# A change to a kernel

A Trainium2 kernel in raw Bass. Each change is traced through the code before it is run; then its result is given, and at the end why.

## The inputs

From the reference program:

~~~python
kernel_name = 'mk_sandwich_d1_jaxref_r4_fd27de'
_drawn_inputs = setup_inputs
def setup_inputs(seed: int=0):
    np.random.seed(seed)
    _w = jnp.asarray
    def _L0_attn_setup():
        import jax, jax.numpy as jnp
        import numpy as np
        key = jax.random.key(seed)
        k1, k2, k3 = jax.random.split(key, 3)
        B, L, D = (8, 1024, 256)
        s = 1.0 / np.sqrt(D)
        return {'x': jax.random.normal(k1, (B, L, D), dtype=jnp.float32), 'Wg': jax.random.normal(k2, (D, D), dtype=jnp.float32) * s, 'bg': jnp.zeros((D,), dtype=jnp.float32), 'Wo': jax.random.normal(k3, (D, D), dtype=jnp.float32) * s, 'bo': jnp.zeros((D,), dtype=jnp.float32)}
    _L0_attn_in = _L0_attn_setup()
    def _L0_ffn_setup():
        import jax, jax.numpy as jnp
        import numpy as np
        E = 8
        C = 320
        D = 256
        H = 1024
        B, S = (4, 512)
        key = jax.random.key(seed)
        ks = jax.random.split(key, 12)
        sc = 0.02
        return {'input': jax.random.normal(ks[0], (B, S, D), jnp.float32), 'router_w': jax.random.normal(ks[1], (D, E), jnp.float32) * sc, 'router_b': jnp.zeros((E,), jnp.float32), 'w1': jax.random.normal(ks[2], (E, D, H), jnp.float32) * sc, 'b1': jnp.zeros((E, H), jnp.float32), 'w2': jax.random.normal(ks[3], (E, H, D), jnp.float32) * sc, 'b2': jnp.zeros((E, D), jnp.float32), 'ow1': jax.random.normal(ks[4], (D, H), jnp.float32) * sc, 'ob1': jnp.zeros((H,), jnp.float32), 'ow2': jax.random.normal(ks[5], (H, D), jnp.float32) * sc, 'ob2': jnp.zeros((D,), jnp.float32)}
    _L0_ffn_in = _L0_ffn_setup()
    _d = {'L0_attn_x': _L0_attn_in['x'], 'L0_attn_Wg': _L0_attn_in['Wg'], 'L0_attn_bg': _L0_attn_in['bg'], 'L0_attn_Wo': _L0_attn_in['Wo'], 'L0_attn_bo': _L0_attn_in['bo'], 'L0_ffn_router_w': _L0_ffn_in['router_w'], 'L0_ffn_router_b': _L0_ffn_in['router_b'], 'L0_ffn_w1': _L0_ffn_in['w1'], 'L0_ffn_b1': _L0_ffn_in['b1'], 'L0_ffn_w2': _L0_ffn_in['w2'], 'L0_ffn_b2': _L0_ffn_in['b2'], 'L0_ffn_ow1': _L0_ffn_in['ow1'], 'L0_ffn_ob1': _L0_ffn_in['ob1'], 'L0_ffn_ow2': _L0_ffn_in['ow2'], 'L0_ffn_ob2': _L0_ffn_in['ob2']}
    _x0 = _d['L0_attn_x']
    _d['L0_attn_x'] = jax.random.normal(jax.random.fold_in(jax.random.key(seed), 1), (16, 1024, 256), dtype=_x0.dtype)
    del _x0
    return _d
def setup_inputs(seed=0):
    import zlib
    import numpy as np
    out = dict(_drawn_inputs(seed))
    spreads = {'L0_attn_bg': (0.0, 0.1),
     'L0_attn_bo': (0.0, 0.1),
     'L0_ffn_router_b': (0.0, 0.1),
     'L0_ffn_b1': (0.0, 0.1),
     'L0_ffn_b2': (0.0, 0.1),
     'L0_ffn_ob1': (0.0, 0.1),
     'L0_ffn_ob2': (0.0, 0.1)}
    factors = {}
    for name, (base, spread) in spreads.items():
        noise = np.random.default_rng([zlib.crc32(name.encode()), seed]).standard_normal(out[name].shape)
        drawn = base * np.exp(spread * noise) if base else spread * noise
        out[name] = jnp.asarray(drawn.astype(out[name].dtype))
    for name, factor in factors.items():
        out[name] = (out[name] * factor).astype(out[name].dtype)
    return out
~~~

## The kernel

This version passes the check below. Parts that the changes do not touch are left out, as marked.

~~~python
from contextlib import ExitStack
import concourse.bass as bass
from concourse import mybir
ALU = mybir.AluOpType
ACT = mybir.ActivationFunctionType
F32 = mybir.dt.float32
F32R = mybir.dt.float32r
BF16 = mybir.dt.bfloat16
I32 = mybir.dt.int32
AX_X = mybir.AxisListType.X
P = 128
D = 256
DC = D // P
H = 1024
HC = H // P
E = 8
C = 320
TG = 4
GT = TG * P
ROW = D + 3
PITCH = 260
# ... lines 22 to 27 stand in the diff
def grp(i, u, k):
    return i + (u + k) // 2, (u + k) % 2
def cnt(g, n, k):
    return g[0] * (2 * n) + (g[1] * n + k)
def landed(g, n=1):
# ... lines 33 to 38 stand in the diff
    B, L, _ = x.shape
    N = B * L
    NG = N // GT
    assert L == 2 * GT and Wg.shape == (D, D) and w1.shape == (E, D, H)
    out_rows = out.rearrange("b l d -> (b l) d")
    with ExitStack() as ctx:
        def sb(name, shape, dt=F32):
            return ctx.enter_context(nc.sbuf_tensor(name, shape, dt))
        def sem(name):
            return ctx.enter_context(nc.semaphore(name))
        def sems(name):
            return [sem(f"{name}{v}") for v in range(2)]
        xbuf = nc.dram_tensor("xbuf", [E * C, ROW], F32).ap()
        st = [sb(f"st{k}", [P, TG, 6]) for k in range(4)]
        stage = sb("stage", [P, 2, 2048])
        WgT = [sb(f"WgT_{p}", [P, DC, D], F32R) for p in ("hi", "lo")]
        WoT = [sb(f"WoT_{p}", [P, DC, D], F32R) for p in ("hi", "lo")]
        W1 = [[sb(f"W1_{p}{v}", [P, DC, H], F32R) for p in ("hi", "lo")] for v in range(2)]
        W2 = [[sb(f"W2_{p}{v}", [P, HC, D], F32R) for p in ("hi", "lo")] for v in range(2)]
        bias_rows = sb("bias_rows", [P, P])
        biasT = sb("biasT", [P, P])
        bo_b = sb("bo_b", [P, D])
        ob2_b = sb("ob2_b", [P, D])
        b2_b = sb("b2_b", [P, E, D])
# ... lines 63 to 67 left out
        xin = [sb(f"xin{v}", [P, TG, D]) for v in range(2)]
        xe = [xin[v][:].rearrange("p t d -> p (t d)")[:, 0:ET * PITCH].rearrange("p (t d) -> p t d", d=PITCH)
              for v in range(2)]
        tok = sb("tok", [P, TG, D])
# ... lines 72 to 77 left out
        hst_lo = sb("hst_lo", [P, DC, GT], F32R)
        att = sb("att", [P, TG, D])
        tok2 = sb("tok2", [P, TG, D])
        xfT_hi = sb("xfT_hi", [P, DC, GT], F32R)
        xfT_lo = sb("xfT_lo", [P, DC, GT], F32R)
        hid = [sb(f"hid{v}", [P, GT]) for v in range(2)]
        hid_hi = [sb(f"hid_hi{r}", [P, GT], F32R) for r in range(4)]
        hid_lo = [sb(f"hid_lo{r}", [P, GT], F32R) for r in range(4)]
        late = [W1[0][p][:].rearrange("p c h -> p (c h)") for p in range(2)]
        def hid_of(j, p, tail=False):
# ... lines 88 to 94 stand in the diff
            return buf[:].rearrange("p t d -> p (t d)").rearrange("p (c n) -> p c n", c=DC)
        W_raw = [outt[n][:, DC:2 * DC, :] for n in range(2)]
        xn_raw = [by_feature(ysb), by_feature(tok2)]
        xf_raw = by_feature(ysb)
        x1 = [sb(f"x1_{v}", [P, TG, PITCH]) for v in range(2)]
        rw = sb("rw", [P, DC, 2 * E], F32R)
        rw_raw = sb("rw_raw", [P, DC, 2 * E])
        neg_bg = sb("neg_bg", [P, DC])
        rb_b = sb("rb_b", [P, E])
        first = sb("first", [P, E])
# ... lines 105 to 112 left out
        rstd = {k: sb(f"rstd{k}", [P, TG]) for k in (0, 1, 3)}
        nmr = {k: sb(f"nmr{k}", [P, TG]) for k in (0, 1, 3)}
# ... lines 115 to 126 left out
        psT = ctx.enter_context(nc.psum_tensor("psT", [P, DC, GT], F32))
# ... lines 128 to 130 left out
        psA_t = psA[:].rearrange("p a (t d) -> p (a t) d", d=D)
        psY_t = psY[:].rearrange("p a (t d) -> p (a t) d", d=D)
        last_sum = (psY_t[:, 0, :], psA_t[:, 0, :], psY_t[:, 2, :])
        logitsT = psT[0:2 * E, 0, :]
        logits = psT[:, 1, 0:P].rearrange("p (t e) -> p t e", t=TG)
        ranks = psA[:, 1, 0:TG * E].rearrange("p (t e) -> p t e", t=TG)
        s_x_in = sems("s_x_in")
# ... lines 138 to 155 left out
        s_rw_hi = sem("s_rw_hi")
        s_rw_lo = sem("s_rw_lo")
        s_ow_hi = sem("s_ow_hi")
        s_ow_lo = sem("s_ow_lo")
        s_biasT = sem("s_biasT")
        s_st = [sem(f"s_st{k}") for k in range(4)]
        s_ag = [sem(f"s_ag{k}") for k in range(4)]
        s_ve = [sem(f"s_ve{k}") for k in range(4)]
        s_rs = [sem(f"s_rs{k}") for k in range(4)]
        s_nm = [sem(f"s_nm{k}") for k in range(4)]
# ... lines 166 to 171 stand in the diff
        s_keep = sem("s_keep")
        s_ngx = sem("s_ngx")
        s_scan = sem("s_scan")
        s_h_hi = sem("s_h_hi")
        s_h_lo = sem("s_h_lo")
        s_wo = sem("s_wo")
        s_att = sem("s_att")
        s_u = sem("s_u")
        s_x1 = sem("s_x1")
        s_tok2 = sem("s_tok2")
# ... lines 182 to 194 left out
        s_scat = sems("s_scat")
# ... lines 196 to 203 left out
        s_st_out = sems("s_st_out")
        s_we = [sems(f"s_we{m}_") for m in (1, 2)]
        s_we_hi = sem("s_we_hi")
        s_we_lo = sem("s_we_lo")
        s_xe = sems("s_xe")
        s_oidx = sem("s_oidx")
        s_pre = sem("s_pre")
        s_fin = sems("s_fin")
# ... lines 212 to 215 left out
        def stage_w1():
            return stage[:, 0, :].rearrange("p (c h) -> p c h", c=DC)
        def stage_w2():
            return stage[:, 1, :].rearrange("p (c d) -> p c d", c=HC)
        @block.sync
        def _(sp):
            def load(g):
                i, v = g
                sp.dma_start(xin[v][:], x[i, v * GT:(v + 1) * GT, :].rearrange("(t p) d -> p t d", p=P))\
                    .then_inc(s_x_in[v], 16)
# ... lines 226 to 237 left out
            for dst, src in ((bo_b[:], bo), (ob2_b[:], ob2), (rb_b[:], router_b)):
                sp.dma_start(dst, src.partition_broadcast(P)).then_inc(s_w["bcast"], 16)
# ... lines 240 to 247 left out
            def load_w1(e):
                i, v = e
                sp.dma_start(stage_w1(), w1[i * 2 + v].rearrange("(c p) h -> p c h", p=P)).then_inc(s_we[0][v], 16)
            def load_w2(e):
                i, v = e
                sp.dma_start(stage_w2(), w2[i * 2 + v].rearrange("(c p) d -> p c d", p=P)).then_inc(s_we[1][v], 16)
            def store(g):
                i, v = g
                t0 = sure(g)
                sp.wait_ge(s_out, cnt(g, 1, 1))
# ... lines 258 to 295 stand in the diff
                rows = xbuf.rearrange("(e c) w -> e c w", c=C)[ei]
                full = (C // P) * P
                sp.dma_start(xe[v][:, 0:C // P, 0:ROW], rows[0:full].rearrange("(t p) c -> p t c", p=P))\
                    .then_inc(s_xe[v], 16)
                sp.dma_start(xe[v][0:C - full, C // P, 0:ROW], rows[full:C]).then_inc(s_xe[v], 16)
            sp.wait_ge(s_we_hi, 4)
            sp.wait_ge(s_we_lo, 4)
            load_w1((0, 1))
            for v in range(2):
                sp.wait_ge(s_scat[v], landed((NG // 2 - 1, 0), TG))
# ... lines 306 to 309 left out
            load_w2((0, 1))
            def estep(i, u):
# ... lines 312 to 316 left out
                load_w1(far)
# ... lines 318 to 321 left out
                load_w2(far)
            for u in range(2):
                estep(0, u)
            with sp.Fori(1, E // 2 - 1) as i:
# ... lines 326 to 328 left out
        def _(pool):
# ... lines 330 to 339 left out
            pool.memset(zrow[:, D:D + 1], NOWHERE)
            pool.iota(first[:], pattern=[[-1, E]], base=E, channel_multiplier=0, allow_small_or_imprecise_dtypes=True)
            pool.iota(row0[:], pattern=[[C, E]], base=-1, channel_multiplier=0, allow_small_or_imprecise_dtypes=True)
            pool.iota(id_int[:], pattern=[[GT, 2], [P, TG]], base=0, channel_multiplier=1).then_inc(s_const, 1)
            pool.wait_ge(s_const, 1)
            for v in range(2):
                pool.tensor_copy(x1[v][:, :, D:D + 1], id_int[:, v, :].unsqueeze(2)).then_inc(s_id, 1)
            def deviation(k, g, n, extra=0, t0=0):
                pool.wait_ge(s_ve[k], cnt(g, 1, 1) + extra)
                pool.tensor_tensor(rstd[k][:, t0:n], veps[k][:, t0:n], mhalf[:, t0:n], ALU.pow).then_inc(s_rs[k], 1)
                pool.wait_ge(s_rs[k], cnt(g, 1, 1) + extra)
                pool.tensor_tensor(nmr[k][:, t0:n], nmean[k][:, t0:n], rstd[k][:, t0:n], ALU.mult).then_inc(s_nm[k], 1)
            def norm0(g):
# ... lines 353 to 362 stand in the diff
                i, v = g
                pool.wait_ge(s_nm[2], cnt(g, 1, 1))
                pool.wait_ge(s_idx, cnt(g, 1, 1))
                pool.sem_inc(s_held, 1)
                for t in tiles:
                    pool.indirect_dma_start(out=xbuf, out_offset=bass.IndirectOffsetOnAxis(idx[v][:, t:t + 1], 0),
                                            in_=x1[v][:, t, 0:ROW], in_offset=None, bounds_check=E * C - 1,
                                            oob_is_err=False).then_inc(s_scat[v], 16)
            def renumber(g):
                i, v = g
                if live(grp(i, v, -2), NG):
                    pool.wait_ge(s_scat[v], landed(grp(i, v, -2), TG))
                    pool.sem_inc(s_held, 1)
                    pool.tensor_scalar(x1[v][:, :, D:D + 1], x1[v][:, :, D:D + 1], float(2 * GT), None, ALU.add)\
                        .then_inc(s_id, 1)
            def deviation2(g):
                i, v = g
                pool.wait_ge(s_ve[2], cnt(g, 1, 1))
                pool.tensor_tensor(x1[v][:, :, D + 1:D + 2], veps[2][:].unsqueeze(2), mhalf[:].unsqueeze(2), ALU.pow)\
                    .then_inc(s_rs[2], 1)
                pool.wait_ge(s_rs[2], cnt(g, 1, 1))
                pool.tensor_tensor(x1[v][:, :, D + 2:D + 3], nmean[2][:].unsqueeze(2), x1[v][:, :, D + 1:D + 2], ALU.mult)\
                    .then_inc(s_nm[2], 1)
            def norm2(g):
# ... lines 387 to 392 left out
                pool.sem_inc(s_held, 1)
                for t in range(TG):
                    last = pool.tensor_scalar(tok2[:, t, :], x1[v][:, t, 0:D], x1[v][:, t, D + 1:D + 2],
                                              x1[v][:, t, D + 2:D + 3], ALU.mult, ALU.add)
                last.then_inc(s_tok2, 1)
            def state_lo(g):
                i, v = g
                pool.wait_ge(s_wo, cnt(g, 2, 0))
                for c in range(DC):
                    pool.wait_ge(s_h_hi, cnt(g, 2, c + 1))
                    pool.tensor_tensor(hst_lo[:, c, :], hst[v][:, c, :], hst_hi[:, c, :].bitcast(F32), ALU.subtract)\
# ... lines 404 to 415 stand in the diff
                    dispatch(now, range(TG))
                if live(far, NG):
                    state_lo(far)
            def overflow_lo(m, q, beside, n):
                W = (W1, W2)[m]
                for half in range(2):
                    cols = slice(q * 1024 + half * 512, q * 1024 + (half + 1) * 512)
                    hi = W[1][0][:].rearrange("p a b -> p (a b)")[:, cols]
                    dst = W[1][1][:].rearrange("p a b -> p (a b)")[:, cols]
                    pool.wait_ge(s_ow_hi, 2 * m + q + 1)
                    pool.wait_ge(beside, n)
                    pool.tensor_tensor(dst, stage[:, m, cols], hi.bitcast(F32), ALU.subtract).then_inc(s_ow_lo, 1)
            def first_step(now, nxt, far):
                overflow_lo(1, 0, s_att, cnt(nxt, 2, 1))
                deviation(1, nxt, TG)
                norm0(far)
# ... lines 432 to 435 left out
            def second_step(prev, now, nxt, far):
                norm0(far)
                deviation(3, prev, TG, t0=sure(prev))
                deviation(1, nxt, TG)
                renumber(nxt)
                norm2(nxt)
                dispatch(now, range(TG))
                state_lo(far)
            deviation(0, (0, 0), TG)
            deviation(0, (0, 1), TG)
            overflow_lo(0, 0, s_scan, 2)
            deviation(1, (0, 0), TG)
            overflow_lo(0, 1, s_x1, 1)
            deviation2((0, 0))
# ... lines 450 to 460 stand in the diff
                    pool.wait_ge(s_out, cnt(grp(i, v, -2), 1, 1) + NG)
                    pool.wait_ge(s_oidx, cnt(grp(i, v, -2), 1, 1))
                else:
                    pool.wait_ge(s_scat[v], landed((NG // 2 - 1, v), TG))
                    pool.wait_ge(s_out, cnt((NG // 2 - 1, v), 1, 1))
                pool.wait_ge(s_tok2, cnt(e, 1, 1) + NG)
                pool.sem_inc(s_held, 1)
                pool.tensor_copy(x1[v][:, 0:ET, 0:D + 1], xe[v][:, 0:ET, 0:D + 1]).then_inc(s_pre, 1)
            def rows_of(e):
                i, v = e
                pool.wait_ge(s_pre, cnt(e, 1, 1))
                if live(grp(i, v, -2), E):
                    pool.wait_ge(s_fin[v], landed(grp(i, v, -2), ET))
                pool.sem_inc(s_held, 1)
                pool.tensor_copy(oidx[v][:].unsqueeze(2), x1[v][:, 0:ET, D:D + 1]).then_inc(s_oidx, 1)
# ... lines 476 to 480 left out
            def store_rows(e):
# ... lines 482 to 484 left out
                pool.sem_inc(s_held, 1)
                for t in range(ET):
                    store_tile(v, t)
            def last_deviation(t):
                e, c = (E // 2 - 1, 1), slice(t, t + 1)
                pool.wait_ge(s_ve[3], cnt(e, 1, 1) + NG + t)
                pool.tensor_tensor(rstd[3][:, c], veps[3][:, c], mhalf[:, c], ALU.pow).then_inc(s_rs[3], 1)
            def last_store(t):
                pool.wait_ge(s_oidx, cnt((E // 2 - 1, 1), 1, 1))
                pool.wait_ge(s_tail_out, t + 1)
                pool.sem_inc(s_held, 1)
# ... lines 496 to 510 left out
            for v in range(2):
                pool.wait_ge(s_st_out[v], landed((NG // 2 - 1, 0)))
            estep(0, 1)
            with pool.Fori(1, E // 2 - 1) as i:
# ... lines 515 to 525 left out
            for v in range(2):
                pool.wait_ge(s_fin[v], landed((E // 2 - 1, 0), ET))
        @block.scalar
        def _(act):
            act.wait_ge(s_warm, 1)
            act.activation(warm[:], warm[:], ACT.Sigmoid)
            act.sem_inc(s_xn_hi, 2 * DC)
            act.sem_inc(s_h_hi, 2 * DC)
            act.sem_inc(s_xf_hi, DC)
            act.sem_inc(s_hid_hi, HC)
# ... lines 536 to 548 left out
            def norm1(g):
                act.wait_ge(s_nm[1], cnt(g, 1, 1))
                act.wait_ge(s_att, cnt(g, 2, 2))
                for t in range(TG):
                    last = act.activation(att[:, t, :], att[:, t, :], ACT.Identity, bias=nmr[1][:, t:t + 1],
                                          scale=rstd[1][:, t:t + 1])
                last.then_inc(s_u, 1)
            def norm3(g, n, base=0, t0=0):
                act.wait_ge(s_nm[3], cnt(g, 1, 1) + base)
                act.wait_ge(s_y, cnt(g, 2, 2) + 2 * base)
                for t in range(t0, n):
                    last = act.activation(ysb[:, t, :], ysb[:, t, :], ACT.Identity, bias=nmr[3][:, t:t + 1],
                                          scale=rstd[3][:, t:t + 1])
                last.then_inc(s_z, 1)
            def xn_hi(g):
                act.wait_ge(s_gate, cnt(g, 2, 0))
                for c in range(DC):
                    act.wait_ge(s_T0, cnt(g, 2, c + 1))
                    act.activation(xnT_hi[:, c, :], psT[:, c, :], ACT.Copy).then_inc(s_xn_hi, 1)
# ... lines 568 to 579 left out
            def xf_hi(g, n, base=0, turned=psT):
# ... lines 581 to 593 left out
            def weights_hi(e, j):
                i, v = e
                m, q = j // 4, j % 4
                if q == 0:
                    act.wait_ge(s_we[m][v], landed(e))
                dst = (W1, W2)[m][v][0][:].rearrange("p a b -> p (a b)")
                act.activation(dst[:, q * 512:(q + 1) * 512], stage[:, m, q * 512:(q + 1) * 512], ACT.Copy)\
                    .then_inc(s_we_hi, 1)
            def step(i, u):
                now, nxt, far = grp(i, u, 0), grp(i, u, 1), grp(i, u, 2)
                run, up, ahead = live(now, NG), live(nxt, NG), live(far, NG)
                def hidden(js):
                    if run:
                        for j in js:
                            relu(now, j, GT, biasT[:, OB1 + j:OB1 + j + 1], at=sure(now) * P)
                if not up:
                    logits_out(now)
                hidden(range(0, 1))
                if up and run:
                    logits_out(now)
                hidden(range(1, 2))
                norm3(grp(i, u, -1), TG, t0=sure(grp(i, u, -1)))
                hidden(range(2, 4))
                if ahead:
                    xn_hi(far)
                if up:
                    norm1(nxt)
                hidden(range(4, 5))
                if not ahead:
                    for j in range(4 * u, 4 * u + 4):
                        weights_hi((0, 0), j)
                hidden(range(5, 6))
                if ahead:
                    sigmoid(far)
                hidden(range(6, 8))
                if up:
                    xf_hi(nxt, GT)
                if ahead:
                    state_hi(far)
# ... lines 633 to 669 left out
            def overflow_hi(m, q):
                dst = (W1, W2)[m][1][0][:].rearrange("p a b -> p (a b)")
                act.wait_ge(s_w[("ow1", "ow2")[m]], 16)
                act.activation(dst[:, q * 1024:(q + 1) * 1024], stage[:, m, q * 1024:(q + 1) * 1024], ACT.Copy)\
                    .then_inc(s_ow_hi, 1)
            def xn_copy(g, cs):
                for c in cs:
                    act.wait_ge(s_T0, cnt(g, 2, c + 1))
                    act.activation(xn_raw[g[1]][:, c, :], psT[:, c, :], ACT.Copy).then_inc(s_xn_raw, 1)
# ... lines 679 to 682 left out
            def first_norm0(g):
                act.wait_ge(s_nm[0], cnt(g, 1, 1))
                act.wait_ge(s_T0, cnt(g, 2, 0))
                for t in range(TG):
                    last = act.activation(tok[:, t, :], xin[g[1]][:, t, :], ACT.Identity, bias=nmr[0][:, t:t + 1],
                                          scale=rstd[0][:, t:t + 1])
                last.then_inc(s_tok, 1)
# ... lines 690 to 709 left out
            with act.Fori(1, NG // 2 - 1) as i:
                for u in range(2):
                    step(i, u)
            for u in range(2):
                step(NG // 2 - 1, u)
# ... lines 715 to 736 left out
            with act.Fori(1, E // 2 - 1) as i:
# ... lines 738 to 742 left out
        def _(dve):
# ... lines 744 to 748 left out
            dve.sem_inc(s_xn_lo, 2 * DC)
            dve.sem_inc(s_xf_lo, DC)
            dve.sem_inc(s_hid_lo, HC)
            def read_rows(k, src, n, t0=0):
                for t in range(t0, n):
                    last = dve.bn_stats(st[k][:, t, :], src(t))
                last.then_inc(s_st[k], 1)
            def moments(k, g, n, base=0, t0=0):
                dve.wait_ge(s_st[k], cnt(g, 1, 1) + base)
                dve.sem_inc(s_held_v, 1)
                for t in range(t0, n):
                    last = dve.bn_aggr(mv[k][:, t, :], st[k][:, t, :])
                last.then_inc(s_ag[k], 1)
                dve.wait_ge(s_nm[k], cnt(g, 1, 0) + base)
                dve.wait_ge(s_ag[k], cnt(g, 1, 1) + base)
                dve.tensor_scalar(veps[k][:, t0:n].unsqueeze(2), mv[k][:, t0:n, 1:2], EPS, None, ALU.add)
                dve.tensor_scalar(nmean[k][:, t0:n].unsqueeze(2), mv[k][:, t0:n, 0:1], -1.0, None, ALU.mult)\
                    .then_inc(s_ve[k], 1)
            def stats(k, src, g, n, base=0):
                read_rows(k, src, n)
# ... lines 769 to 776 stand in the diff
            def xn_lo(g):
                dve.wait_ge(s_gate, cnt(g, 2, 0))
                for c in range(DC):
                    dve.wait_ge(s_xn_hi, cnt(g, 2, c + 1))
                    dve.tensor_tensor(xnT_lo[:, c, :], psT[:, c, :], xnT_hi[:, c, :].bitcast(F32), ALU.subtract)\
# ... lines 782 to 790 stand in the diff
                    dve.wait_ge(s_h_lo, cnt(grp(i, v, -2), 2, 2))
                for c in cs:
                    gated(g, c)
                    scanned(g, c)
            def gated(g, c):
                dve.wait_ge(s_keep, cnt(g, 2, c + 1))
                dve.scalar_tensor_tensor(out=ngx[:, c, :], in0=keep[:, c, :], scalar=-1.0, in1=psT[:, c, :],
                                         op0=ALU.add, op1=ALU.mult).then_inc(s_ngx, 1)
            def scanned(g, c):
                i, v = g
# ... lines 801 to 806 left out
            def attended(g):
                for a in range(2):
                    dve.wait_ge(s_wo, cnt(g, 2, a + 1))
                    dve.tensor_tensor(att[:, 2 * a:2 * a + 2, :], psA_t[:, 2 * a:2 * a + 2, :],
                                      bo_b[:].unsqueeze(1).to_broadcast([P, 2, D]), ALU.add).then_inc(s_att, 1)
            def stats1(g):
                dve.wait_ge(s_att, cnt(g, 2, 2))
                stats(1, lambda t: att[:, t, :], g, TG)
            def residual1(g):
                i, v = g
# ... lines 817 to 822 stand in the diff
                i, v = g
                dve.wait_ge(s_z, cnt(g, 1, 1))
                if live(grp(i, v, -2), NG):
                    dve.wait_ge(s_st_out[v], landed(grp(i, v, -2)))
                t0 = sure(g)
                dve.tensor_tensor(outt[v][:, t0:TG, :], ysb[:, t0:TG, :], x1[v][:, t0:TG, 0:D], ALU.add)\
                    .then_inc(s_out, 1)
            def read_rows2a(g):
                dve.wait_ge(s_x1, cnt(g, 1, 1))
                read_rows(2, lambda t: x1[g[1]][:, t, 0:D], TG)
            def stats2(g):
                read_rows2a(g)
                moments(2, g, TG)
            def xf_lo(g, n, base=0, turned=psT):
# ... lines 837 to 864 left out
            def place(g):
# ... lines 866 to 880 left out
                if live(grp(i, v, -2), NG):
                    dve.wait_ge(s_scat[v], landed(grp(i, v, -2), TG))
# ... lines 883 to 887 left out
            def result(g, bias, n, base=0, t0=0):
# ... lines 889 to 891 left out
                if t0:
                    dve.tensor_tensor(ysb[:, t0:n, :], psY_t[:, t0:n, :], bias.to_broadcast([P, n - t0, D]), ALU.add)\
                        .then_inc(s_y, 2)
                    return
                for a in range(2):
                    k = min(n - 2 * a, 2)
                    dve.tensor_tensor(ysb[:, 2 * a:2 * a + k, :], psY_t[:, 2 * a:2 * a + k, :],
                                      bias.to_broadcast([P, k, D]), ALU.add).then_inc(s_y, 1)
            def read_rows3(g, n, base=0, t0=0):
                dve.wait_ge(s_y, cnt(g, 2, 2) + 2 * base)
                read_rows(3, lambda t: ysb[:, t, :], n, t0)
            def stats3(g, n, base=0, t0=0):
                read_rows3(g, n, base, t0)
                moments(3, g, n, base, t0)
            def weights_lo(e, j):
# ... lines 907 to 909 left out
                dst = (W1, W2)[m][v][1][:].rearrange("p a b -> p (a b)")[:, q * 512:(q + 1) * 512]
                dve.wait_ge(s_we_hi, cnt(e, 8, j + 1))
                dve.tensor_tensor(dst, stage[:, m, q * 512:(q + 1) * 512], hi.bitcast(F32), ALU.subtract)\
                    .then_inc(s_we_lo, 1)
            def norm2(g, src, n, base=0):
                i, v = g
                if base:
                    dve.wait_ge(s_xe[v], landed(g, 2))
# ... lines 918 to 920 left out
                for t in range(n):
                    last = dve.tensor_scalar(tok2[:, t, :], src[v][:, t, 0:D], src[v][:, t, D + 1:D + 2],
                                             src[v][:, t, D + 2:D + 3], ALU.mult, ALU.add)
                last.then_inc(s_tok2, 1)
            def residual3(e):
# ... lines 926 to 928 left out
                if live(grp(i, v, -2), E):
                    dve.wait_ge(s_fin[v], landed(grp(i, v, -2), ET))
                dve.sem_inc(s_held_v, 1)
                dve.tensor_tensor(outt[v][:, 0:ET, :], ysb[:, 0:ET, :], x1[v][:, 0:ET, 0:D], ALU.add)\
# ... lines 933 to 943 left out
            def last_out(e, t):
# ... lines 945 to 947 left out
                dve.scalar_tensor_tensor(out=outt[v][:, t, :], in0=ysb[:, t, :], scalar=rstd[3][:, t:t + 1],
                                         in1=x1[v][:, t, 0:D], op0=ALU.mult, op1=ALU.add).then_inc(s_tail_out, 1)
            def last_rows(e):
# ... lines 951 to 956 left out
                dve.wait_ge(s_fin[v], landed(grp(i, v, -2), ET))
# ... lines 958 to 961 left out
            def rows3(e, n):
                dve.wait_ge(s_nm[3], cnt(e, 1, 1) + NG)
                for t in range(n):
                    last = dve.tensor_scalar(ysb[:, t, :], ysb[:, t, :], rstd[3][:, t:t + 1], nmr[3][:, t:t + 1],
                                             ALU.mult, ALU.add)
                last.then_inc(s_z, 1)
            def step(i, u):
                now, nxt, far = grp(i, u, 0), grp(i, u, 1), grp(i, u, 2)
                run, up, ahead = live(now, NG), live(nxt, NG), live(far, NG)
                def low(*js):
# ... lines 972 to 977 stand in the diff
                    place(now)
                    low(1)
                else:
                    low(0, 1)
                if run and up:
                    choose(now)
# ... lines 984 to 994 stand in the diff
                if ahead:
                    xn_lo(far)
                if up:
                    residual1(nxt)
                    stats2(nxt)
                low(4, 5)
                if ahead:
                    recurrence(far)
                else:
                    if up:
                        norm2(nxt, x1, TG)
                    for j in range(4 * u, 4 * u + 4):
                        weights_lo((0, 0), j)
# ... lines 1008 to 1021 stand in the diff
                    result(now, ob2_b[:].unsqueeze(1), TG, t0=sure(now))
                if run and up:
                    stats3(now, TG, t0=sure(now))
            def first_step(now, nxt, far, next_x):
                dve.wait_ge(s_rw_hi, 1)
                dve.tensor_tensor(rw[:, :, E:2 * E], rw_raw[:, :, 0:E], rw[:, :, 0:E].bitcast(F32), ALU.subtract)\
                    .then_inc(s_rw_lo, 1)
                turned_lo(0, WgT)
                turned_lo(1, WoT)
                attended(nxt)
                dve.sem_inc(s_h_lo, DC)
                stats1(nxt)
                stats0(far)
# ... lines 1035 to 1040 left out
                stats0(next_x)
# ... lines 1042 to 1047 left out
            def second_step(prev, now, nxt, far, next_x):
# ... lines 1049 to 1067 left out
                read_rows0(next_x)
                low(7)
                xf_lo(nxt, GT)
                moments(0, next_x, TG)
# ... lines 1072 to 1077 left out
            def first_rows(k, dst, src, n=1):
                dve.wait_ge(s_nm[k], n)
                for t in range(TG):
                    last = dve.tensor_scalar(dst[:, t, :], src[:, t, 0:D], rstd[k][:, t:t + 1], nmr[k][:, t:t + 1],
                                             ALU.mult, ALU.add)
                return last
            stats0((0, 0))
            first_rows(0, tok, xin[0]).then_inc(s_tok, 1)
            dve.wait_ge(s_biasT, 1)
            dve.tensor_scalar(neg_bg[:], biasT[:, BG:BG + DC], -1.0, None, ALU.mult).then_inc(s_biasT, 1)
            dve.wait_ge(s_T0, DC)
            dve.tensor_copy(xn_raw[0][:, 1, :], psT[:, 1, :]).then_inc(s_xn_raw_v, 1)
            stats0((0, 1))
            recurrence((0, 0))
            dve.wait_ge(s_w["bcast"], 48)
            attended((0, 0))
            dve.sem_inc(s_h_lo, DC)
            stats1((0, 0))
            gated((0, 1), 0)
            first_rows(1, att, att).then_inc(s_u, 1)
            residual1((0, 0))
            stats2((0, 0))
            gated((0, 1), 1)
            scanned((0, 1), 0)
            norm2((0, 0), x1, TG)
            scanned((0, 1), 1)
# ... lines 1104 to 1110 stand in the diff
                step(*grp(NG // 2 - 2, u, 0))
            last_group = (NG // 2 - 1, 1)
            def estep(i, u):
                prev, now, nxt = grp(i, u, -1), grp(i, u, 0), grp(i, u, 1)
                for j in range(HC):
                    lo(now, j, C, EL1, tail=not live(nxt, E))
                    if j == 0:
                        if live(prev, E):
                            read_rows3(prev, ET, NG)
                        else:
                            read_rows3(last_group, TG)
                    if j == 1:
                        if live(prev, E):
                            moments(3, prev, ET, NG)
                        else:
                            moments(3, last_group, TG)
# ... lines 1127 to 1144 left out
            with dve.Fori(1, E // 2 - 1) as i:
# ... lines 1146 to 1151 left out
        def _(pe):
# ... lines 1153 to 1166 left out
            def split_product(dst, w, ws, r, rs, k, last_k):
                w_hi, w_lo = w[0][ws], w[1][ws]
                r_hi, r_lo = r[0][rs], r[1][rs]
                pe.matmul(dst, w_hi, r_hi, start=(k == 0), stop=False)
                pe.matmul(dst, w_hi, r_lo, start=False, stop=False)
                return pe.matmul(dst, w_lo, r_hi, start=False, stop=(k == last_k))
            ALL = slice(None)
            def transposes0(g):
                pe.wait_ge(s_tok, cnt(g, 1, 1))
                prev = grp(g[0], g[1], -2)
                if live(prev, NG):
                    pe.wait_ge(s_oh, cnt(prev, 1, 1))
                for c in range(DC):
                    for t in range(TG):
                        last = pe.transpose(psT[:, c, t * P:(t + 1) * P], tok[:, t, c * P:(c + 1) * P], ident[:])
                    last.then_inc(s_T0, 1)
# ... lines 1183 to 1206 left out
            def transposes1(g, n, base=0):
                pe.wait_ge(s_tok2, cnt(g, 1, 1) + base)
                if base == 0:
# ... lines 1210 to 1212 left out
                    elif live(g, NG):
# ... lines 1214 to 1218 left out
                for c in range(DC):
                    for t in range(n):
                        last = pe.transpose(psT[:, c, t * P:(t + 1) * P], tok2[:, t, c * P:(c + 1) * P], ident[:])
# ... lines 1222 to 1234 left out
            def logits_by_token(g):
                pe.wait_ge(s_lgT_sb, cnt(g, 1, 1))
                pe.sem_inc(s_held_pe, 1)
                pe.transpose(psT[:, 1, 0:P], lgT[:], ident[:]).then_inc(s_lg, 1)
# ... lines 1239 to 1254 left out
            def layer2(g, j, n, w, base=0, t0=0, tail=False):
                pe.wait_ge(s_hid_lo, cnt(g, HC, j + 1) + base)
                for t in range(t0, n):
                    tile = (ALL, slice(t * P, (t + 1) * P))
                    hi, lo_ = hid_of(j, 0, tail)[tile], hid_of(j, 1, tail)[tile]
                    dst = last_sum[t] if tail else psY_t[:, t, :]
                    pe.matmul(dst, hi, w[0][:, j, :], start=(j == 0 and (tail or t % 2 == 0)), stop=False,
                              skip_group_check=True)
                    pe.matmul(dst, hi, w[1][:, j, :], start=False, stop=False, skip_group_check=True)
                    last = pe.matmul(dst, lo_, w[0][:, j, :], start=False, stop=(j == HC - 1), skip_group_check=True)
# ... lines 1265 to 1267 left out
            def step(i, u):
                now, nxt, far = grp(i, u, 0), grp(i, u, 1), grp(i, u, 2)
                run, up, ahead = live(now, NG), live(nxt, NG), live(far, NG)
                if run:
                    pe.wait_ge(s_xf_hi, cnt(now, 2, 2))
                    pe.wait_ge(s_xf_lo, cnt(now, 2, 2))
                if run and not up:
                    route(now)
                    layer1(now, 0, GT, W1[1])
                    logits_by_token(now)
                    layer1(now, 1, GT, W1[1])
                elif run:
                    layer1(now, 0, GT, W1[1])
                    route(now)
                    layer1(now, 1, GT, W1[1])
                if up:
                    project(nxt, range(0, 2))
                    logits_by_token(now)
                    project(nxt, range(2, TG))
                for j in range(2, HC):
                    if run:
# ... lines 1289 to 1294 stand in the diff
                        layer2(now, j - 2, TG, W2[1])
                    if j == 5 and ahead:
                        gate(far)
                if up:
                    transposes1(nxt, TG)
                elif run:
                    transposes1((0, 0), ET, NG)
                if run:
                    layer2(now, HC - 2, TG, W2[1])
                    layer2(now, HC - 1, TG, W2[1])
            def gate_whole(g):
                if g[1]:
                    pe.wait_ge(s_att, cnt(g, 2, 0))
                for m in range(DC):
                    for k in range(DC):
                        if g[1]:
                            pe.wait_ge(s_xn_raw, 2 + k)
                        elif k:
# ... lines 1313 to 1402 left out
            keep_clock(3)
            project_whole(A, 0)
            project_whole(A, 1)
            pe.wait_ge(s_ngx, cnt(A, 2, 2))
            transposes0(B)
            keep_clock(2)
            gate_whole(B)
            keep_clock(4)
            keep_clock(24)
            project_whole(B, 0)
# ... lines 1413 to 1419 stand in the diff
                step(NG // 2 - 1, u)
            def estep(i, u):
                now, nxt = grp(i, u, 0), grp(i, u, 1)
                pe.wait_ge(s_we_lo, cnt(now, 8, 4))
                pe.wait_ge(s_xf_hi, cnt(now, 2, 2) + 2 * NG)
                pe.wait_ge(s_xf_lo, cnt(now, 2, 2) + 2 * NG)
                if not live(nxt, E):
                    for j in range(HC):
                        layer1(now, j, C, W1[u], EL1)
                        if j == 3:
# ... lines 1430 to 1453 left out
            with pe.Fori(1, E // 2 - 1) as i:
# ... lines 1455 to 1474 left out
~~~

## The check

Each version is built for the chip and then run in the instruction-level simulator with its race detector on. The run must end, and the outputs must be finite and agree with the reference within bounds. A version can fail by a data race, a semaphore race, a deadlock, NaN or inf, wrong values, a read of memory that it has not written, or a refusal by the build. The simulator fills memory that was never written with NaN and refuses most reads of bytes that still belong to an earlier tile.

## Change 1, to the kernel above

~~~diff
--- before.py
+++ after.py
@@ -22,6 +22,7 @@
 ET = -(-C // P)
 QUAD = P // TG
 SQ = 32
+PIPED = 6
 EPS = 1e-5
 NOWHERE = 1.0e6
 TIE = 2.0 ** -25
@@ -33,6 +34,8 @@
     return g[0] * (16 * n) + 16 * n
 def live(g, n):
     return not isinstance(g[0], int) or 0 <= 2 * g[0] + g[1] < n
+def piped(g):
+    return not isinstance(g[0], int) or 2 * g[0] + g[1] >= PIPED
 def sure(g):
     return C // P if isinstance(g[0], int) and 2 * g[0] + g[1] == 0 else 0
 def sandwich_kernel(nc, x, Wg, bg, Wo, bo, router_w, router_b, w1, b1, w2, b2, ow1, ob1, ow2, ob2, out):
@@ -88,7 +91,10 @@
             if tail and j >= 4:
                 return late[p][:, (j - 4) * GT:(j - 3) * GT]
             return (hid_hi, hid_lo)[p][j % 4]
-        tok_blocks = late[1][:, 0:TG * D].bitcast(F32).rearrange("p (t d) -> p t d", d=D)
+        tok_blocks = [stage[:, 1, v * TG * D:(v + 1) * TG * D].rearrange("p (t d) -> p t d", d=D) for v in range(2)]
+        x_ahead = stage[:, 0, 0:TG * D].rearrange("p (t d) -> p t d", d=D)
+        def xin_of(g):
+            return x_ahead if piped(g) else xin[g[1]]
         ysb = sb("ysb", [P, TG, D])
         outt = [sb(f"outt{v}", [P, TG, D]) for v in range(2)]
         def by_feature(buf):
@@ -166,6 +172,8 @@
         s_tok = sem("s_tok")
         s_T0 = sem("s_T0")
         s_blocks = sems("s_blocks")
+        s_x_ahead = sems("s_x_ahead")
+        s_held_sp = sem("s_held_sp")
         s_xn_hi = sem("s_xn_hi")
         s_xn_lo = sem("s_xn_lo")
         s_gate = sem("s_gate")
@@ -258,38 +266,55 @@
                 sp.dma_start(out[i, v * GT + t0 * P:(v + 1) * GT, :].rearrange("(t p) d -> p t d", p=P),
                              outt[v][:, t0:TG, :])\
                     .then_inc(s_st_out[v], 16)
+            def load_ahead(g):
+                i, v = g
+                sp.wait_ge(s_tok, cnt(g, 1, 0))
+                sp.sem_inc(s_held_sp, 1)
+                sp.dma_start(x_ahead, x[i, v * GT:(v + 1) * GT, :].rearrange("(t p) d -> p t d", p=P))\
+                    .then_inc(s_x_ahead[v], 16)
             def exchange_blocks(g):
                 i, v = g
                 src = tok[:].rearrange("p t d -> p (t d)").rearrange("p (n c) -> p n c", c=P)
-                dst = tok_blocks.rearrange("p t d -> p (t d)").rearrange("p (n c) -> p n c", c=P)
+                dst = tok_blocks[v].rearrange("p t d -> p (t d)").rearrange("p (n c) -> p n c", c=P)
                 sp.wait_ge(s_tok, cnt(g, 1, 1))
+                sp.sem_inc(s_held_sp, 1)
+                sp.wait_ge(s_T0, cnt(grp(i, v, -1), 2, 0))
+                sp.sem_inc(s_held_sp, 1)
                 for a in range(P // SQ):
                     for b in range(P // SQ):
                         sp.dma_start(dst[a * SQ:(a + 1) * SQ, :, b * SQ:(b + 1) * SQ],
                                      src[b * SQ:(b + 1) * SQ, :, a * SQ:(a + 1) * SQ]).then_inc(s_blocks[v], 16)
-            def step(i, u, later=True):
-                prev, nxt, turn, far = grp(i, u, -1), grp(i, u, 1), grp(i, u, 2), grp(i, u, 3)
-                if later and live(turn, NG):
-                    exchange_blocks(turn)
+            def step(i, u):
+                prev, nxt, far, beyond = grp(i, u, -1), grp(i, u, 1), grp(i, u, 3), grp(i, u, 4)
+                if piped(beyond) and live(beyond, NG):
+                    load_ahead(beyond)
                 if live(prev, NG):
                     store(prev)
                 if live(far, NG):
                     sp.wait_ge(s_x1, cnt(nxt, 1, 1))
                     load(far)
+                    if piped(far):
+                        exchange_blocks(far)
             sp.wait_ge(s_x1, 1)
             load((1, 0))
-            step(0, 0, later=False)
+            step(0, 0)
             sp.wait_ge(s_ow_hi, 4)
             sp.wait_ge(s_ow_lo, 8)
             sp.wait_ge(s_l2, HC)
-            load_w1((0, 0))
-            load_w2((0, 0))
-            step(0, 1, later=False)
-            with sp.Fori(1, NG // 2 - 2) as i:
+            step(0, 1)
+            for u in range(2):
+                step(1, u)
+            with sp.Fori(2, NG // 2 - 2) as i:
                 for u in range(2):
                     step(i, u)
-            for u in range(4):
-                step(*grp(NG // 2 - 2, u, 0))
+            step(NG // 2 - 2, 0)
+            sp.wait_ge(s_tok, NG)
+            load_w1((0, 0))
+            step(NG // 2 - 2, 1)
+            sp.wait_ge(s_T0, 2 * NG)
+            load_w2((0, 0))
+            for u in range(2):
+                step(NG // 2 - 1, u)
             def load_rows(e):
                 i, v = e
                 ei = i * 2 + v
@@ -353,10 +378,14 @@
                 i, v = g
                 deviation(0, g, TG)
                 pool.wait_ge(s_nm[0], cnt(g, 1, 1))
-                pool.wait_ge(s_T0, cnt(g, 2, 0))
+                before = grp(i, v, -1)
+                if piped(before):
+                    pool.wait_ge(s_blocks[before[1]], landed((before[0] - PIPED // 2, before[1]), (P // SQ) ** 2))
+                else:
+                    pool.wait_ge(s_T0, cnt(g, 2, 0))
                 pool.sem_inc(s_held, 1)
                 for t in range(TG):
-                    last = pool.tensor_scalar(tok[:, t, :], xin[v][:, t, :], rstd[0][:, t:t + 1], nmr[0][:, t:t + 1],
+                    last = pool.tensor_scalar(tok[:, t, :], xin_of(g)[:, t, :], rstd[0][:, t:t + 1], nmr[0][:, t:t + 1],
                                               ALU.mult, ALU.add)
                 last.then_inc(s_tok, 1)
             def dispatch(g, tiles):
@@ -404,12 +433,17 @@
                         .then_inc(s_h_lo, 1)
             def step(i, u):
                 prev, now, nxt, far = grp(i, u, -1), grp(i, u, 0), grp(i, u, 1), grp(i, u, 2)
-                if live(far, NG):
-                    norm0(far)
+                beyond = grp(i, u, 3)
                 if live(prev, NG):
                     deviation(3, prev, TG, t0=sure(prev))
+                if not piped(far):
+                    norm0(far)
+                elif live(beyond, NG):
+                    norm0(beyond)
                 if live(nxt, NG):
                     deviation(1, nxt, TG)
+                    if piped(beyond) and not piped(far):
+                        norm0(beyond)
                     renumber(nxt)
                     norm2(nxt)
                 if live(now, NG):
@@ -450,11 +484,13 @@
             pool.wait_ge(s_xbuf0, 16)
             first_step((0, 0), (0, 1), (1, 0))
             second_step((0, 0), (0, 1), (1, 0), (1, 1))
-            with pool.Fori(1, NG // 2 - 1) as i:
+            for u in range(2):
+                step(1, u)
+            with pool.Fori(2, NG // 2 - 2) as i:
                 for u in range(2):
                     step(i, u)
-            for u in range(2):
-                step(NG // 2 - 1, u)
+            for u in range(4):
+                step(*grp(NG // 2 - 2, u, 0))
             def keep_rows(e):
                 i, v = e
                 if live(grp(i, v, -2), E):
@@ -769,8 +805,11 @@
                 moments(k, g, n, base)
             def read_rows0(g):
                 i, v = g
-                dve.wait_ge(s_x_in[v], landed(g))
-                read_rows(0, lambda t: xin[v][:, t, :], TG)
+                if piped(g):
+                    dve.wait_ge(s_x_ahead[v], landed((i - PIPED // 2, v)))
+                else:
+                    dve.wait_ge(s_x_in[v], landed(g))
+                read_rows(0, lambda t: xin_of(g)[:, t, :], TG)
             def stats0(g):
                 read_rows0(g)
                 moments(0, g, TG)
@@ -782,9 +821,9 @@
                         .then_inc(s_xn_lo, 1)
             def turn_blocks(g):
                 i, v = g
-                dve.wait_ge(s_blocks[v], landed((i - 2, v), (P // SQ) ** 2))
+                dve.wait_ge(s_blocks[v], landed((i - PIPED // 2, v), (P // SQ) ** 2))
                 for c in range(DC):
-                    dve.transpose(psT[:, c, :], tok_blocks[:, :, c * P:(c + 1) * P]).then_inc(s_T0, 1)
+                    dve.transpose(psT[:, c, :], tok_blocks[v][:, :, c * P:(c + 1) * P]).then_inc(s_T0, 1)
             def recurrence(g, cs=range(DC)):
                 i, v = g
                 if live(grp(i, v, -2), NG):
@@ -817,6 +856,8 @@
                 if live(grp(i, v, -2), NG):
                     dve.wait_ge(s_scat[v], landed(grp(i, v, -2), TG))
                     dve.wait_ge(s_out, cnt(grp(i, v, -2), 1, 1))
+                if piped(g):
+                    dve.wait_ge(s_x_in[v], landed(g))
                 dve.wait_ge(s_u, cnt(g, 1, 1))
                 dve.tensor_tensor(x1[v][:, :, 0:D], att[:], xin[v][:], ALU.add).then_inc(s_x1, 1)
             def residual2(g):
@@ -972,6 +1013,8 @@
                     if run:
                         for j in js:
                             lo(now, j, GT, at=sure(now) * P)
+                if piped(grp(i, u, 3)) and not piped(far):
+                    stats0(grp(i, u, 3))
                 if not up:
                     choose(now)
                     low(0)
@@ -984,11 +1027,11 @@
                 if up:
                     attended(nxt)
                     stats1(nxt)
+                if ahead and piped(far):
+                    turn_blocks(far)
                 if live(grp(i, u, -1), NG):
                     residual2(grp(i, u, -1))
                 low(2)
-                if ahead:
-                    turn_blocks(far)
                 if run and up:
                     place(now)
                 low(3)
@@ -1008,14 +1051,12 @@
                 low(6)
                 if run and not up:
                     norm2((0, 0), xe, ET, NG)
-                next_x = grp(i, u, 3)
+                next_x = grp(i, u, 4 if piped(grp(i, u, 3)) else 3)
                 if live(next_x, NG):
-                    read_rows0(next_x)
+                    stats0(next_x)
                 low(7)
                 if up:
                     xf_lo(nxt, GT)
-                if live(next_x, NG):
-                    moments(0, next_x, TG)
                 if run and not up:
                     xf_lo((0, 0), C, NG)
                 if run:
@@ -1104,7 +1145,9 @@
             dve.wait_ge(s_w["b2"], 16)
             first_step(*(grp(0, 0, k) for k in range(4)))
             second_step(*(grp(0, 0, k) for k in range(5)))
-            with dve.Fori(1, NG // 2 - 2) as i:
+            for u in range(2):
+                step(1, u)
+            with dve.Fori(2, NG // 2 - 2) as i:
                 for u in range(2):
                     step(i, u)
             for u in range(4):
@@ -1289,6 +1332,8 @@
                         layer1(now, j, GT, W1[1])
                         if j == 2:
                             pe.wait_ge(s_y, cnt(now, 2, 0))
+                    if j == 3 and ahead and not piped(far):
+                        transposes0(far)
                     if run:
                         if j == (3 if up else 2):
                             rank(now)
@@ -1413,7 +1458,9 @@
             first_transposes1(A, psY)
             first_step(A, B, (1, 0))
             second_step(A, B, (1, 0), (1, 1))
-            with pe.Fori(1, NG // 2 - 1) as i:
+            for u in range(2):
+                step(1, u)
+            with pe.Fori(2, NG // 2 - 1) as i:
                 for u in range(2):
                     step(i, u)
             for u in range(2):
~~~

### Trace

1. Hunks in order.
 - `PIPED = 6` and `piped(g)`: true for group number 2i+v >= 6 and for any loop-variable group.
 - `tok_blocks` moves from `late[1]` to the two halves of `stage[:, 1]`. `x_ahead` is the first half of `stage[:, 0]`. `xin_of` selects between `x_ahead` and `xin`.
 - New semaphores `s_x_ahead` and `s_held_sp`.
 - Sync: new `load_ahead`. `exchange_blocks` moves behind `load(far)`. Loop bounds are peeled, and `load_w1`/`load_w2` move late.
 - Pool: `norm0` gets a new wait and source, `step` is reordered, and the loop is peeled.
 - Vector: `read_rows0`, `turn_blocks`, `residual1` and `step` change, and the loop is peeled.
 - Tensor: `transposes0(far)` at `j == 3` for unpiped groups, and the loop is peeled.

2. Sizes. N = 16·1024 = 16384, GT = 512, so NG = 32 and NG//2 = 16. A tile of TG·D = 1024 fp32 fills half of a 2048-wide stage row. `tok_blocks[0]` and `tok_blocks[1]` are columns 0–1023 and 1024–2047 of `stage[:, 1]`, and `x_ahead` is columns 0–1023 of `stage[:, 0]`. The views are in bounds, and no SBUF is added.

3. Is `stage` free when it is reused? The overflow weights pass through it first. Sync waits `s_ow_hi` for 4 and `s_ow_lo` for 8 before `step(0, 1)`. The first `load_ahead` falls in a later step, since `step(0, 0)` has beyond = 4 and `step(0, 1)` has beyond = 5, both unpiped. At the far end `load_w1((0, 0))` waits `s_tok` for 32, which covers the last Pool read of `x_ahead`, and `load_w2` waits `s_T0` for 64, which covers the last block transpose. Both reuses are ordered.

4. Which trips call `stats0` and `norm0`? Vector, by step number k = 2i+u: k = 2 does `stats0(5)`. k = 3 does `stats0(6)` near its start and `stats0(7)` later. k = 4 does 8, and k = 27 does 31. Pool: k = 2 does `norm0(4)`. k = 3 does `norm0(5)`, then `norm0(6)` after `deviation(1, nxt)`. k = 4 does 7, and k = 28 does 31. Each group appears once, in ascending order on both engines, so the `s_ve[0]` and `s_nm[0]` counts match their groups.

5. Which trips load on Sync? `load((1, 0))` brings in group 2. `step(0, 0)` has far = 3 and `step(0, 1)` has far = 4. `step(1, 0)` is k = 2: far = 5 and beyond = `grp(1, 0, 4)` = (3, 0), group 6, which is piped and live. So this is the first trip to call `load_ahead`, and it is also the trip that loads group 5.

6. Order inside that trip. `step` issues `if piped(beyond) and live(beyond, NG): load_ahead(beyond)` first, then `store(prev)`, then `sp.wait_ge(s_x1, ...)` and `load(far)`. `load_ahead((3, 0))` starts with `sp.wait_ge(s_tok, cnt(g, 1, 0))`, and cnt((3,0),1,0) = 3·2 + 0 = 6. Sync therefore cannot reach `load((2, 1))` until `s_tok` is 6.

7. Who brings `s_tok` to 6? It rises by one per group: `first_rows(0, tok, xin[0]).then_inc(s_tok, 1)` for group 0, `first_norm0` for a start-up group, then `last.then_inc(s_tok, 1)` in `norm0`. `transposes0(g)` waits `cnt(g, 1, 1)`, which is group number plus one, and the new `sp.wait_ge(s_tok, NG)` treats 32 as all groups done. So 6 means that groups 0 to 5 are normalized, and the sixth increment is `norm0((2, 1))`.

8. What does `norm0((2, 1))` need? Its `deviation(0, g, TG)` waits `s_ve[0]` for 6, raised by `stats0((2, 1))` on Vector at k = 2. Group 5 is unpiped, so `read_rows0` waits `s_x_in[1]` for landed((2, 1)) = 2·16 + 16 = 48. Lane 1 gets 16 from group 1, 16 from group 3 and 16 from group 5. The third is exactly `load((2, 1))`, which sits behind the wait of step 6.

9. Could group 5 be loaded by some other line? Sync's preamble lines 226–237 and 240–247 are left out. The printed main sequence loads group 2 explicitly and then far = 3, 4, 5 in turn; with an extra earlier load of group 5, lane 1 would receive groups 1, 5, 3 and the `landed` counts would no longer name their groups. `xin[1]` also has one buffer, which holds group 3 until `residual1` of group 3; the `s_x1` wait before `load(far)` is there for that reason. No earlier load fits.

10. Could a later producer give the sixth increment? `norm0(6)` comes after `norm0(5)` on Pool, and its statistics need `load_ahead(6)` itself. Neither can rescue the wait. The cycle is: Sync holds `load(5)` behind `s_tok` >= 6; Pool's `norm0(5)` waits for `s_ve[0]`; Vector's `stats0(5)` waits for `s_x_in[1]` >= 48; that needs Sync.

11. Does the steady state show the same cycle? At k = 4, `load_ahead(8)` waits `s_tok` for 8, meaning `norm0(7)`. Pool runs that in its step 4 from `x_ahead` filled by `load_ahead(7)` on Sync's k = 3 trip. No load behind the wait is needed, so the arrangement holds in the loop. The fault belongs to the changeover, where group 5 still comes through `xin` in the trip that already looks ahead to 6.

12. Remaining places, briefly. `transposes0(far)` on Tensor at k = 2 writes `psT` after waiting `s_oh` for group 2, after Vector's choice has used the logits, by the name of the wait (lines 837–864 are left out). The Vector transposes write fp32 words, which the Trainium skill allows VectorE to write into PSUM. `residual1` gains its `s_x_in` wait, because a piped group's own statistics no longer wait for `xin`. `norm0` for a piped predecessor waits for all 16 block copies before rewriting `tok`: 16 DMAs of 16 give 256 per group, and `landed` with n = 16 gives 256 for (3, 0), from i − 3 = 0.

13. Weighing. The circular wait depends on no timing: it is met on every schedule once Sync enters `step(1, 0)`, before any piped data is used. No race or wrong value can surface ahead of it from the piped path, because the first `load_ahead` never issues. The forecast is a deadlock with Sync stuck on `s_tok` >= 6.

Verdict before the run: it deadlocks (chance of passing: 4 in 100).

### Result

The version deadlocked.

~~~text
DeadlockException: Deadlock detected!
simulate(): machine quiescent with 37 timeline(s) still parked — deadlock:
  core 0 I-1494: parked on SemWait { wait: SyncWait { sync_type: semaphore, id: 187, ant_name: Some("s_l1"), wait_mode: sem_ge_reg, wait_value: None, wait_reg: Some("Activation_tmp_1491") }, receive_overhead_ns: 4 }
  core 0 I-2816: parked on SemWait { wait: SyncWait { sync_type: semaphore, id: 101, ant_name: Some("s_x_in1"), wait_mode: sem_ge_imm, wait_value: Some(48), wait_reg: None }, receive_overhead_ns: 7 }
  core 0 I-5148: parked on SemWait { wait: SyncWait { sync_type: semaphore, id: 190, ant_name: Some("s_hid_lo"), wait_mode: sem_ge_imm, wait_value: Some(24), wait_reg: None }, receive_overhead_ns: 29 }
[cut]
~~~

## Trying a fix

Steps 6 to 10 found this. I-2816, on `s_x_in1` for 48, is the Vector wait for group 5. PE's I-5148, on `s_hid_lo` for 24, needs group 2's last `lo`, behind it. Only the changeover trip must issue `load(far)` before `load_ahead(beyond)`.

~~~diff
--- before.py
+++ after.py
@@ -287,5 +287,6 @@
             def step(i, u):
                 prev, nxt, far, beyond = grp(i, u, -1), grp(i, u, 1), grp(i, u, 3), grp(i, u, 4)
-                if piped(beyond) and live(beyond, NG):
+                ahead = piped(beyond) and live(beyond, NG)
+                if ahead and piped(far):
                     load_ahead(beyond)
                 if live(prev, NG):
@@ -296,4 +297,6 @@
                     if piped(far):
                         exchange_blocks(far)
+                    elif ahead:
+                        load_ahead(beyond)
             sp.wait_ge(s_x1, 1)
             load((1, 0))
~~~

Group 5 now loads once `s_x1` reaches 4, so `stats0` and `norm0` of group 5 can finish and `load_ahead` of group 6 gets its `s_tok` of 6. Vector's early `stats0` of group 6 needs nothing later. All counts and the steady loop stay the same. The risk is a race on `psT`, `stage` or a semaphore that the deadlock hid, perhaps at a left-out line; the printed orders look closed. Chance of passing: 77 in 100.

The patched version passed the check.

The run confirms that issuing `load(far)` first in the changeover trip removes the deadlock; the patched version was not run on a chip. The patch cures the fault and adds no order to the steady loop. It keeps the `s_tok` wait of 6, so the load of group 6 gives up an overlap with `norm0((2, 1))`. The message names no engine for I-5148; that it is PE's is read from `layer2`, whose printed wait comes to 24 for group 2 at j = 7.

## Why change 1 failed

The deciding rule comes from the code: a queue's wait must not depend on a load issued later on that queue. Before the change, the waits in Sync's `step` were for `s_x1` of an older group, from its second trip on for the store's `s_out`, and from its third trip on for `s_tok` in `exchange_blocks(turn)`, and all three rest on loads already issued. A chip would hang too: the waits are in the program, and the debugging page of the Trainium skill lists unsatisfiable semaphore waits as a cause of hangs (not run).

The trace in hindsight. Steps 6 to 8 decided it, and they hold. Step 9 rested partly on left-out Sync lines; the Vector wait parked on lane 1 settles that no hidden load supplies group 5 in time. Step 12's reading of `s_oh` went by its name, and step 7's account of `first_norm0` by lines partly left out. The patched version supports step 11: from group 7 on, the load ahead keeps its place and its wait, and the run ends.

To carry over. When a look-ahead load guarded by a reuse wait is put ahead of older loads on one queue, trace the first trip of the new buffer: check whether the awaited count needs a load still behind that wait, and whether any earlier reader exists.
